# A change to a kernel

A Trainium2 kernel in Tile. Each change is traced through the code before it is run; then its result is given, and at the end why.

## The inputs

From the reference program:

~~~python
kernel_name = 'mk_xattn_ffn_d2_seqx_r4_82c9ed'
~~~

The reference program's inputs, by name, type and shape:

~~~text
x: float32 [16, 128, 512]
ctx_2048: float32 [16, 128, 512]
pos_BxS2: int32 [16, 128]
itok_BxS_4096_4607: int32 [16, 128]
L0_xattn_ln_w: float32 [512]
L0_xattn_ln_b: float32 [512]
L0_xattn_wq: float32 [2048, 512]
L0_xattn_wq_scale: float32 []
L0_xattn_q_in_scale: float32 [512]
L0_xattn_wqx: float32 [2048, 512]
L0_xattn_wqx_scale: float32 []
L0_xattn_qx_in_scale: float32 [512]
L0_xattn_wk: float32 [1024, 512]
L0_xattn_wk_scale: float32 []
L0_xattn_k_in_scale: float32 [512]
L0_xattn_wv: float32 [1024, 512]
L0_xattn_wv_scale: float32 []
L0_xattn_v_in_scale: float32 [512]
L0_xattn_w_kv_x: float32 [2048, 512]
L0_xattn_qln_w: float32 [128]
L0_xattn_qln_b: float32 [128]
L0_xattn_kln_w: float32 [128]
L0_xattn_kln_b: float32 [128]
L0_xattn_qxln_w: float32 [128]
L0_xattn_qxln_b: float32 [128]
L0_xattn_kxln_w: float32 [128]
L0_xattn_kxln_b: float32 [128]
L0_xattn_wproj: float32 [512, 4096]
L0_xattn_proj_w_scale: float32 []
L0_xattn_proj_in_scale: float32 []
L0_xattn_proj_smooth: float32 [4096]
L0_ffn_Wg: float32 [512, 8]
L0_ffn_w1: float32 [8, 512, 2048]
L0_ffn_w2: float32 [8, 2048, 512]
L1_xattn_Wq: float32 [2048, 512]
L1_xattn_Wk: float32 [512, 512]
L1_xattn_Wv: float32 [512, 512]
L1_xattn_Wo: float32 [512, 2048]
L1_xattn_q_norm_w: float32 [128]
L1_xattn_k_norm_w: float32 [128]
L1_ffn_router_w: float32 [8, 512]
L1_ffn_w1: float32 [8, 704, 512]
L1_ffn_w2: float32 [8, 512, 352]
~~~

## The kernel

This version passes the check below. Parts that the changes do not touch are left out, as marked.

~~~python
from contextlib import ExitStack
import numpy as np
import concourse.bass as bass
import concourse.tile as tile
from concourse import mybir
from concourse.masks import make_identity
from concourse._compat import with_exitstack
F32 = mybir.dt.float32
BF16 = mybir.dt.bfloat16
I32 = mybir.dt.int32
U32 = mybir.dt.uint32
U16 = mybir.dt.uint16
F32R = mybir.dt.float32r
AF = mybir.ActivationFunctionType
ALU = mybir.AluOpType
AX = mybir.AxisListType
PSUM = bass.MemoryType.PSUM
DRAM = bass.MemoryType.DRAM
P = 128
NB = 16
D = 512
NC = D // P
NH = 16
G0 = 8
G1 = 4
E = 8
SPAN = NB * P
CAP = 640
# ... lines 29 to 31 left out
W_UNITS = 28
RAW_BUFS = 3
NBLK1 = (2 * SPAN + E * (P - 1)) // P
FW1 = NC * 2 * FF1
FW = FW1 + 3 * D
FP8_MAX = 448.0
SCALE = float(np.float32(1.0 / np.sqrt(128.0)))
TWO_PI = float(2.0 * np.pi)
TWO_PI_A = 6.28125
TWO_PI_B = float(np.float32(TWO_PI - TWO_PI_A))
TWO_PI_C = float(TWO_PI - TWO_PI_A - TWO_PI_B)
ROUND = 12582912.0
V_LNW, V_LNB, V_INS, V_SMOOTH, V_QLN, V_SCALARS, V_END = 0, 4, 8, 24, 56, 64, 70
QLN_W, QLN_B, KLN_W, KLN_B, QXLN_W, QXLN_B, KXLN_W, KXLN_B = range(V_QLN, V_QLN + 8)
S_WQ, S_WK, S_WV, S_WQX, S_PROJ_W, S_PROJ_IN = range(V_SCALARS, V_SCALARS + 6)
class InOrder:
    def __init__(self, tc, engine):
        self.tc, self.engine = tc, engine
    def __getattr__(self, name):
        call = getattr(self.engine, name)
        def emit(*args, **kwargs):
            return self.tc.keep_in_program_order(call(*args, **kwargs))
        return emit
class Engines:
    def __init__(self, tc, nc):
        self.tensor, self.vector = InOrder(tc, nc.tensor), InOrder(tc, nc.vector)
        self.scalar, self.gpsimd = InOrder(tc, nc.scalar), InOrder(tc, nc.gpsimd)
        self.sync = nc.sync
class Ops:
    def __init__(self, nc, tc, const):
        self.nc, self.tc, self.uid = nc, tc, 0
        self.ident = self.t(const, [P, P], F32, "ident")
        make_identity(nc, self.ident)
        self.ones = self.t(const, [P, P], F32, "ones")
        nc.gpsimd.memset(self.ones, 1.0)
        self.before = self.t(const, [P, P], F32, "before")
        nc.gpsimd.affine_select(
            out=self.before, in_=self.ones, pattern=[[1, P]], compare_op=ALU.is_gt,
            fill=0.0, base=0, channel_multiplier=-1,
        )
        self.iota = self.t(const, [P, P], F32, "iota")
        nc.gpsimd.iota(
            self.iota, pattern=[[1, P]], base=0, channel_multiplier=0,
            allow_small_or_imprecise_dtypes=True,
        )
        self.tok = self.t(const, [P, NB], F32, "tok")
        nc.gpsimd.iota(
            self.tok, pattern=[[P, NB]], base=0, channel_multiplier=1,
            allow_small_or_imprecise_dtypes=True,
        )
        self.tok1 = self.t(const, [P, NB], F32, "tok1")
        nc.gpsimd.iota(
            self.tok1, pattern=[[P, NB]], base=1, channel_multiplier=1,
            allow_small_or_imprecise_dtypes=True,
        )
        self.mhalf = self.t(const, [P, 16], F32, "mhalf")
        nc.gpsimd.memset(self.mhalf, -0.5)
    def t(self, pool, shape, dt, tag, bufs=None):
        self.uid += 1
        return pool.tile(shape, dt, name=f"{tag}_{self.uid}", tag=tag, bufs=bufs)
    def rsqrt(self, out, in_):
        self.nc.gpsimd.tensor_tensor(out, in_, self.mhalf[:, : in_.shape[1]], ALU.pow)
    def ln_stats(self, pool, in_, eps):
        nc = self.nc
        st = self.t(pool, [P, 6], F32, "ln_st", 2)
        mv = self.t(pool, [P, 2], F32, "ln_mv", 2)
        nc.vector.bn_stats(st, in_)
        nc.vector.bn_aggr(mv, st)
        rs = self.t(pool, [P, 1], F32, "ln_rs", 2)
        nc.vector.tensor_scalar(rs, mv[:, 1:2], eps, None, ALU.add)
        return mv, rs
    def layernorm(self, pool, out, in_, eps):
        mv, rs = self.ln_stats(pool, in_, eps)
        self.rsqrt(rs, rs)
        self.nc.vector.tensor_scalar(out, in_, mv[:, 0:1], rs, ALU.subtract, ALU.mult)
    def transpose4(self, psum, in_, n=4):
        ps = self.t(psum, [P, n, P], F32, "tr")
        for c in range(n):
            self.nc.tensor.transpose(ps[:, c, :], in_[:, c * P : (c + 1) * P], self.ident)
        return ps
class Router:
    def __init__(self, ops, pool, x_dram, w, probs, hi_first, rows, turned):
        nc = ops.nc
        self.ops, self.pool, self.x_dram = ops, pool, x_dram
        self.w, self.probs, self.hi_first = w, probs, hi_first
        self.rows, self.turned = rows, turned
        t = ops.t
        self.macc = t(pool, [P, E], F32, "r_macc")
        nc.gpsimd.memset(self.macc, 0.0)
        self.table = t(pool, [P, 2 * P], F32, "r_table")
        nc.gpsimd.memset(self.table, 0.0)
        self.weight = t(pool, [P, NB, 2], F32, "r_weight")
        self.expert = t(pool, [P, NB, 2], F32, "r_expert")
        self.pos = t(pool, [P, NB, 2], F32, "r_pos")
        self.onehot = t(pool, [P, NB, 2, E], F32, "r_onehot")
        self.base = t(pool, [P, E], F32, "r_base")
        nc.vector.tensor_scalar(self.base, ops.iota[:, :E], float(SPAN), None, ALU.mult)
class Routing:
    def __init__(self, router, j, x, work, psum):
        self.r, self.j, self.x, self.work, self.psum = router, j, x, work, psum
    def tile(self, shape, dt, tag, bufs):
        return self.r.ops.t(self.work, shape, dt, tag, bufs)
    def stats(self):
        self.mv, self.rs = self.r.ops.ln_stats(self.work, self.x, 1e-5)
    def power(self):
        self.r.ops.rsqrt(self.rs, self.rs)
    def normed(self):
        nc, j = self.r.ops.nc, self.j
        self.xn = self.tile([P, D], F32, *self.r.rows)
        nc.vector.tensor_scalar(
            self.xn, self.x, self.mv[:, 0:1], self.rs, ALU.subtract, ALU.mult
        )
        nc.sync.dma_start(out=self.r.x_dram[j * P : (j + 1) * P, :], in_=self.xn)
    def turn(self):
        self.ps = self.r.ops.transpose4(self.psum, self.xn)
    def turned(self):
        self.xT = self.tile([P, NC, P], F32, *self.r.turned)
        self.r.ops.nc.scalar.copy(self.xT, self.ps)
    def logits(self):
        r = self.r
        self.pl = r.ops.t(self.psum, [P, D], F32, "mm")
        for c in range(NC):
            r.ops.nc.tensor.matmul(
                self.pl[:, :E], self.xT[:, c, :], r.w[:, c, :], start=(c == 0), stop=(c == NC - 1)
            )
    def top(self):
        nc = self.r.ops.nc
        self.v = self.tile([P, E], F32, "r_v", 2)
        self.mx = self.tile([P, E], F32, "r_mx", 2)
        self.s1 = self.tile([P, 4], F32, "r_s1", 2)
        if self.r.probs:
            nc.vector.tensor_reduce(self.s1[:, 0:1], self.pl[:, :E], AX.X, ALU.max, negate=True)
        else:
            nc.vector.tensor_copy(self.v, self.pl[:, :E])
            nc.vector.max(self.mx, self.v)
            nc.vector.tensor_scalar(self.s1[:, 0:1], self.mx[:, 0:1], -1.0, None, ALU.mult)
    def exps(self):
        nc, s1 = self.r.ops.nc, self.s1
        if self.r.probs:
            nc.scalar.activation(
                self.v, self.pl[:, :E], AF.Exp, bias=s1[:, 0:1], scale=1.0, accum_out=s1[:, 1:2]
            )
        else:
            nc.scalar.activation(
                s1[:, 1:2], self.mx[:, 1:2], AF.Exp, bias=s1[:, 0:1], scale=1.0
            )
    def choice(self):
# ... lines 179 to 190 left out
        ix = self.tile([P, E], U32, "r_ix", 2)
# ... lines 192 to 199 left out
        self.mask = self.tile([P, E], F32, "r_mask", 2)
        nc.vector.tensor_tensor(self.mask, oh[:, 0, :], oh[:, 1, :], ALU.add)
    def ranks(self):
        ops = self.r.ops
        self.pp = ops.t(self.psum, [P, D], F32, "mm")
        ops.nc.tensor.matmul(self.pp[:, :E], ops.before, self.mask, start=True, stop=False)
        ops.nc.tensor.matmul(self.pp[:, :E], ops.ones, self.r.macc, start=False, stop=True)
    def slots(self):
        r, j = self.r, self.j
# ... lines 209 to 211 left out
        slots = self.tile([P, E], F32, "r_slots", 2)
        nc.vector.tensor_tensor(slots, self.pp[:, :E], r.base, ALU.add)
        prod = self.tile([P, 2, E], F32, "r_prod", 2)
# ... lines 215 to 217 left out
        slot = self.tile([P, 2], F32, "r_slot", 2)
        nc.vector.tensor_reduce(slot, prod, AX.X, ALU.add)
        nc.vector.scalar_tensor_tensor(
            r.pos[:, j, :], ex, -float(SPAN), slot, ALU.mult, ALU.add
        )
        si = self.tile([P, 3, 2], I32, "r_si", 2)
# ... lines 224 to 226 left out
        self.lohi = self.tile([P, 2, 2], F32, "r_lohi", 2)
        nc.vector.tensor_copy(self.lohi, si[:, 1:3, :])
    def onehots(self):
# ... lines 230 to 232 left out
        self.one = self.tile([P, 2, P], F32, "r_one", 1)
        self.two = self.tile([P, 2, 2 * P], F32, "r_two", 1)
# ... lines 235 to 242 left out
    def entry(self):
        r = self.r
        self.pt = r.ops.t(self.psum, [P, D], F32, "mm")
        for k in range(2):
            r.ops.nc.tensor.matmul(
                self.pt[:, : 2 * P], self.one[:, k, :], self.two[:, k, :],
                start=(k == 0), stop=(k == 1),
            )
    def entered(self):
        r = self.r
        r.ops.nc.vector.tensor_tensor(r.table, r.table, self.pt[:, : 2 * P], ALU.add)
def project(ops, psum, xT, w, cols):
    ps = ops.t(psum, [P, D], F32, "mm")
    for c in range(NC):
        ops.nc.tensor.matmul(
            ps, xT[:, c, :], w[:, c, cols], start=(c == 0), stop=(c == NC - 1)
        )
    return ps
QUARTERS = ((1, 0), (1, 1), (0, 0), (0, 1))
KINDS = ("q", "k", "v", "qx")
MADE = (("qx",), ("k", "v"), ("q",), ())
WEIGHTS = ("k", "q0", "v", "q1", "p0", "p1")
BANKS0 = {"mm": 3, "tr": 2, "sc": 1, "pv": 1, "po": 1}
ORDER = (
    ("nm1", 4), ("cm0", 4), ("lnT", 1), ("kT", 2), ("trR", 6), ("ca0", 4), ("ln1", 0), ("po1", 5),
    ("trQ0", 2), ("qn1", 3), ("rxT", 6), ("ren", 8), ("trP0", 3), ("qT0", 2), ("rtb", 8),
    ("cs0", 4), ("rpl", 7), ("wmsk", 2), ("rl", 6), ("exp1", 4), ("Kp", 1), ("rsl", 7), ("Vp", 2),
    ("zmul", 1), ("xr", 5), ("lnp1", 0), ("wadd", 2), ("zclip", 1), ("sc0", 2), ("wsub", 2),
    ("rmx", 6), ("zmsk", 1), ("rex", 6), ("lnn1", 0), ("wmul", 1), ("sqK", 1), ("pn1", 4),
    ("rch", 6), ("trP1", 4), ("ln2", 0), ("zadd", 1), ("pT1", 4), ("nm0", 2), ("rn1", 5),
    ("rsK", 1), ("zsub", 1), ("exp0", 2), ("Qp1", 2), ("kn", 1), ("pv1", 4), ("rlh", 7),
    ("cy1", 4), ("Qp0", 1), ("lnp2", 0), ("pT0", 3), ("trQ1", 3), ("lnn2", 0), ("pn0", 2),
    ("cm1", 4), ("v", 2), ("sqQ0", 1), ("trX", 0), ("wclip", 1), ("rp1", 5), ("po0", 4),
    ("ca1", 4), ("rsQ0", 1), ("pv0", 3), ("rn2", 5), ("qT1", 3), ("trK", 1), ("cs1", 4),
    ("sc1", 3), ("cy0", 3), ("qn0", 1), ("sqQ1", 2), ("rsQ1", 2),
)
STEP_NAMES = {
    "rn1": "stats", "rp1": "power", "rn2": "normed", "trR": "turn", "rxT": "turned",
    "rl": "logits", "rmx": "top", "rex": "exps", "rch": "choice", "rpl": "ranks",
    "rsl": "slots", "rlh": "onehots", "ren": "entry", "rtb": "entered",
}
def first_head(quarter):
    half, part = QUARTERS[quarter]
    return half * NH + part * 8
def flat(a):
    return a.rearrange("p c t -> p (c t)")
def heads(a):
    return a.rearrange("p (h d) -> p h d", d=P)
class Layer0:
    def __init__(self, ops, args, x_dram, vec, router, small, wpool, work, dram, banks):
        nc, t = ops.nc, ops.t
        self.ops, self.args, self.x_dram, self.vec, self.router = ops, args, x_dram, vec, router
        self.wpool, self.work, self.banks = wpool, work, banks
        self.kept = {
            kind: [t(dram, [P, D], F32, f"kept_{kind}{b}") for b in range(NB)]
            for kind in ("lnT", *KINDS)
        }
        self.rin = t(small, [P, 16], F32, "rin")
        nc.vector.reciprocal(self.rin, vec[:, V_INS : V_INS + 16])
        self.rsm = t(small, [P, 32], F32, "rsm")
        nc.vector.reciprocal(self.rsm, vec[:, V_SMOOTH : V_SMOOTH + 32])
        self.ws2 = t(small, [P, 4], F32, "ws2")
        nc.vector.scalar_tensor_tensor(
            self.ws2, vec[:, S_WQ : S_WQ + 4], 1.0 / P, vec[:, S_WQ : S_WQ + 4], ALU.mult, ALU.mult
        )
        self.pscale = t(small, [P, 1], F32, "pscale")
        nc.vector.tensor_tensor(
            self.pscale, vec[:, S_PROJ_W : S_PROJ_W + 1], vec[:, S_PROJ_IN : S_PROJ_IN + 1],
            ALU.mult,
        )
        self.lw = t(small, [P, 8], F32, "lw")
        for i, (col, scale, by) in enumerate((
            (QLN_W, S_WQ, SCALE), (QLN_B, None, SCALE), (KLN_W, S_WK, 1.0), (KLN_B, None, 1.0),
            (QXLN_W, S_WQX, SCALE), (QXLN_B, None, SCALE), (KXLN_W, None, 1.0),
            (KXLN_B, None, 1.0),
        )):
            s = 1.0 if scale is None else vec[:, scale : scale + 1]
            nc.vector.tensor_scalar(
                self.lw[:, i : i + 1], vec[:, col : col + 1], s, by, ALU.mult, ALU.mult
            )
        self.w = {}
        self.units = W_UNITS
        self.todo = [(q, what) for q in range(4) for what in WEIGHTS]
        self.pieces = [p for q, what in self.todo for p in self.pieces_of(q, what)]
        self.begun, self.finished = [], set()
        self.at = [{} for _ in range(4 * NB)]
    def is_pair(self, quarter, what):
        return QUARTERS[quarter][0] == 0 or what not in ("k", "v")
    def pieces_of(self, quarter, what):
        n = NC if self.is_pair(quarter, what) else NC // 2
        return [(quarter, what, i) for i in range(n)]
    def source(self, quarter, what):
        half, part = QUARTERS[quarter]
        a = self.args
        if what in ("k", "v"):
            if half == 0:
                return a["w" + what], slice(part * D, (part + 1) * D), 0, 1 + "kv".index(what)
            at = (0 if what == "k" else G0 * P) + part * D
            return a["wkvx"], slice(at, at + D), 0, None
        i = int(what[1])
        if what[0] == "q":
            at = part * 2 * D + i * D
            return (a["wq"], slice(at, at + D), 0, 0) if half == 0 else (
                a["wqx"], slice(at, at + D), 0, 3
            )
        return a["wproj"], slice(0, D), first_head(quarter) + 4 * i, None
    def mean(self, w):
        nc = self.ops.nc
        m = self.ops.t(self.wpool, [P, 4], F32, "mean", 3)
        nc.vector.tensor_reduce(m, heads(w), AX.X, ALU.add)
        nc.vector.tensor_scalar(m, m, 1.0 / P, None, ALU.mult)
        return m
    def centre(self, w, m):
        self.ops.nc.gpsimd.tensor_tensor(
            heads(w), heads(w), m.unsqueeze(2).to_broadcast([P, 4, P]), ALU.subtract
        )
    def prepare(self, quarter, what, i):
        ops, nc, t = self.ops, self.ops.nc, self.ops.t
        src, cols, row, ins = self.source(quarter, what)
        made = {}
        if not self.is_pair(quarter, what):
            w = t(self.wpool, [P, 2, D], F32, "w", W_UNITS)
            self.w[quarter, what, i] = w
            nc.sync.dma_start(out=w, in_=src[:, 2 * i : 2 * i + 2, cols])
            calls = [lambda: None]
            if what == "k":
                for c in range(2):
                    calls.append(lambda c=c: made.update({c: self.mean(w[:, c, :])}))
                for c in range(2):
                    calls.append(lambda c=c: self.centre(w[:, c, :], made[c]))
            return calls
        raw = t(self.wpool, [P, D], F32, "raw", RAW_BUFS)
        nc.sync.dma_start(out=raw, in_=src[:, row + i, cols])
        def cut():
            made["cut"] = t(self.wpool, [P, D], F32, "cut", 2)
            nc.vector.tensor_scalar(
                made["cut"].bitcast(U32), raw.bitcast(U32), 12, 12, ALU.logical_shift_right,
                ALU.logical_shift_left,
            )
        def halves():
            w = self.w[quarter, what, i] = t(self.wpool, [P, 2, D], F32R, "w", W_UNITS)
            nc.scalar.copy(w[:, 0, :], made["cut"])
            nc.gpsimd.tensor_tensor(w[:, 1, :], raw, made["cut"], ALU.subtract)
        calls = [lambda: None]
        if ins is not None:
            at = V_INS + 4 * ins + i
            s = self.vec[:, at : at + 1]
            calls.append(lambda: nc.scalar.activation(raw, raw, AF.Copy, scale=s))
        if what[0] in "qk":
            calls.append(lambda: made.update(m=self.mean(raw)))
            calls.append(lambda: self.centre(raw, made["m"]))
        return calls + [cut, halves]
    def weight_step(self):
        if self.pieces and len(self.begun) < RAW_BUFS and self.units:
            self.units -= 1
            piece = self.pieces.pop(0)
            self.begun.append((piece, self.prepare(*piece)))
        if self.begun:
            piece, calls = self.begun.pop(0)
            calls.pop(0)()
            if calls:
                self.begun.append((piece, calls))
            else:
                self.finished.add(piece)
    def weight(self, quarter, what):
        pieces = self.pieces_of(quarter, what)
        while not all(p in self.finished for p in pieces):
            assert self.begun or self.units
            self.weight_step()
        return [self.w[p] for p in pieces]
    def used(self, n, what):
        quarter, b = divmod(n, NB)
        if b == NB - 1:
            self.units += len(self.pieces_of(quarter, what))
    def project(self, n, xT, what):
        quarter = n // NB
        ops, nc = self.ops, self.ops.nc
        ps = ops.t(self.banks, [P, D], F32, "mm")
        pair = self.is_pair(quarter, what)
        ws = [(u, i) for u in self.weight(quarter, what) for i in range(2)]
        for at, (u, i) in enumerate(ws):
            c = at // 2 if pair else at
            nc.tensor.matmul(
                ps, xT[:, c, :], u[:, i, :], start=(at == 0), stop=(at == len(ws) - 1)
            )
        self.used(n, what)
        return ps
    def squares(self, ps):
        nc, t = self.ops.nc, self.ops.t
        sq = t(self.work, [P, P], F32, "hn_sq", 2)
        ss = t(self.work, [P, 4], F32, "hn_ss", 4)
        for h in range(4):
            nc.scalar.activation(
                sq, ps[:, h * P : (h + 1) * P], AF.Square, accum_out=ss[:, h : h + 1]
            )
        return ss
    def head_rsqrt(self, ss, ws2):
        rs = self.ops.t(self.work, [P, 4], F32, "hn_rs", 4)
        self.ops.nc.gpsimd.tensor_scalar(rs, ss, ws2, 1e-5, ALU.mult, ALU.add)
        self.ops.rsqrt(rs, rs)
        return rs
    def head_scale(self, ps, rs, tag):
        out = self.ops.t(self.work, [P, D], F32, tag, 1 if tag == "kn" else 2)
        self.ops.nc.vector.tensor_tensor(
            heads(out), heads(ps), rs.unsqueeze(2).to_broadcast([P, 4, P]), ALU.mult
        )
        return out
    def affine(self, pt, col, tag, bufs):
        out = self.ops.t(self.work, [P, 4, P], F32, tag, bufs)
        self.ops.nc.scalar.activation(
            out, pt, AF.Identity, bias=self.lw[:, col + 1 : col + 2],
            scale=self.lw[:, col : col + 1],
        )
        return out
    def grid(self, y):
        nc = self.ops.nc
        m = self.ops.t(self.work, [P, 4, P], BF16, "q_m", 2)
        nc.vector.tensor_scalar(m.bitcast(U16), y.bitcast(U16), 0x7FFF, None, ALU.bitwise_and)
        nc.vector.tensor_scalar(m, m, 1.5 * 2.0**-6, 2.0**20, ALU.max, ALU.mult)
        return m
    def on_grid(self, engine, y, m):
        c = self.ops.t(self.work, [P, 4, P], F32, "q_c", 2)
        engine.tensor_tensor(c, y, m, ALU.add)
        return c
    def load(self, n):
        ops, nc, t, work, s = self.ops, self.ops.nc, self.ops.t, self.work, self.at[n]
        quarter, b = divmod(n, NB)
# ... lines 470 to 478 left out
        if quarter in (1, 2):
            s["lnT"] = t(work, [P, NC, P], F32, "lnT", 2)
            nc.sync.dma_start(out=flat(s["lnT"]), in_=self.kept["lnT"][b])
        if quarter in (1, 3):
            s["xq"] = t(work, [P, NC, P], F32R, "xq", 3)
            self.fetch("q" if quarter == 3 else "qx", b, s["xq"])
    def load_v(self, n):
        ops, t, s = self.ops, self.ops.t, self.at[n]
        quarter, b = divmod(n, NB)
        if QUARTERS[quarter][0] == 1:
            s["xv"] = t(self.work, [P, NC, P], F32, "xv", 2)
            ops.nc.sync.dma_start(out=s["xv"], in_=self.args["ctxT"][b])
        else:
            s["xv"] = t(self.work, [P, NC, P], F32R, "xv", 2)
            self.fetch("v", b, s["xv"])
    def load_x(self, n):
        quarter, b = divmod(n, NB)
        x = self.at[n]["xr"] = self.ops.t(self.work, [P, D], F32, "xr", 3)
        old = self.args["x"][b * P : (b + 1) * P, :] if quarter == 0 else self.x_dram[b]
        self.ops.nc.sync.dma_start(out=x, in_=old)
    def fetch(self, kind, b, out):
        self.ops.nc.sync.dma_start(out=flat(out).bitcast(F32), in_=self.kept[kind][b])
    def step(self, name, n):
        ops, nc, t, work = self.ops, self.ops.nc, self.ops.t, self.work
        quarter, b = divmod(n, NB)
        half = QUARTERS[quarter][0]
        s = self.at[n]
        if name in STEP_NAMES:
            if quarter == 3:
                if name == "rn1":
                    s["job"] = Routing(self.router, b, s["xr"], work, self.banks)
                getattr(s["job"], STEP_NAMES[name])()
            return
# ... lines 512 to 547 left out
        elif name == "xr":
            x = s["xr"]
            nc.vector.scalar_tensor_tensor(x, s["po"], self.pscale, x, ALU.mult, ALU.add)
            nc.sync.dma_start(out=self.x_dram[b], in_=x)
    def norm_step(self, name, b, s):
        ops, nc, t, vec, x = self.ops, self.ops.nc, self.ops.t, self.vec, s["x"]
        what = name[2:]
        if what in ("1", "2"):
            s["mv"], s["rs"] = ops.ln_stats(self.work, x, 1e-5)
        elif what in ("p1", "p2"):
            ops.rsqrt(s["rs"], s["rs"])
        elif what in ("n1", "n2"):
            nc.vector.tensor_scalar(x, x, s["mv"][:, 0:1], s["rs"], ALU.subtract, ALU.mult)
        elif name == "trX":
            s["x_tr"] = ops.transpose4(self.banks, x)
        else:
            lnT = s["lnT"] = t(self.work, [P, NC, P], F32, "lnT", 2)
            for c in range(NC):
                nc.scalar.activation(
                    lnT[:, c, :], s["x_tr"][:, c, :], AF.Identity,
                    bias=vec[:, V_LNB + c : V_LNB + c + 1],
                    scale=vec[:, V_LNW + c : V_LNW + c + 1],
                )
            nc.sync.dma_start(out=self.kept["lnT"][b], in_=flat(lnT))
    def made_step(self, what, kind, b, s):
        ops, nc, t, work = self.ops, self.ops.nc, self.ops.t, self.work
# ... lines 574 to 593 left out
    def chunk_step(self, name, c, n, s):
        ops, nc, t, work = self.ops, self.ops.nc, self.ops.t, self.work
        quarter = n // NB
# ... lines 597 to 606 left out
        elif name == "trQ":
            s["q_tr", c] = ops.transpose4(self.banks, s["qn", c])
        elif name == "qT":
            s["qT", c] = self.affine(s["q_tr", c], 0 if half == 0 else 4, "qT", 1)
        elif name == "sc":
            sc = s["sc", c] = t(self.banks, [P, 4, P], F32, "sc")
            for h in range(4):
                nc.tensor.matmul(
                    sc[:, h, :], s["qT", c][:, h, :], s["kT"][:, 2 * c + h // 2, :],
                    start=True, stop=True,
                )
        elif name == "nm":
            nm = s["nm", c] = t(work, [P, 4], F32, "sm_nm", 2)
            nc.vector.tensor_reduce(nm, s["sc", c], AX.X, ALU.max, negate=True)
        elif name == "exp":
            p = s["p", c] = t(work, [P, 4, P], F32, "p", 2)
            ss = s["ss", c] = t(work, [P, 4], F32, "sm_ss", 2)
            for h in range(4):
                nc.scalar.activation(
                    p[:, h, :], s["sc", c][:, h, :], AF.Exp, bias=s["nm", c][:, h : h + 1],
                    scale=1.0, accum_out=ss[:, h : h + 1],
                )
        elif name == "pn":
# ... lines 630 to 633 left out
        elif name == "trP":
            s["p_tr", c] = ops.transpose4(self.banks, flat(s["p", c]))
        elif name == "pT":
            pT = s["pT", c] = t(work, [P, 4, P], F32, "pT", 1)
            nc.scalar.copy(pT, s["p_tr", c])
        elif name == "pv":
            pv = s["pv", c] = t(self.banks, [P, 4, P], F32, "pv")
            for g in range(2):
                nc.tensor.matmul(
                    pv[:, 2 * g : 2 * g + 2, :], s["v"][:, (2 * c + g) * P : (2 * c + g + 1) * P],
                    s["pT", c][:, 2 * g : 2 * g + 2, :], start=True, stop=True,
                )
        elif name == "cy":
            y = s["cy", c] = t(work, [P, 4, P], BF16, "c_y", 2)
            h0 = first_head(quarter) + 4 * c
            nc.vector.tensor_tensor(
                y, s["pv", c], self.rsm[:, h0 : h0 + 4].unsqueeze(2).to_broadcast([P, 4, P]),
                ALU.mult,
            )
        elif name == "cm":
            y = s["cy", c]
            nc.vector.tensor_scalar(y, y, FP8_MAX, -FP8_MAX, ALU.min, ALU.max)
            s["cm", c] = self.grid(y)
        elif name == "ca":
            s["cc", c] = self.on_grid(nc.vector, s["cy", c], s["cm", c])
        elif name == "cs":
            cq = s["cq", c] = t(work, [P, 4, P], F32R, "cq", 2)
            nc.vector.tensor_tensor(cq, s["cc", c], s["cm", c], ALU.subtract)
        elif name == "po":
            if c == 0:
                s["po"] = t(self.banks, [P, D], F32, "po")
            ws = self.weight(quarter, f"p{c}")
            for h in range(4):
                for i in range(2):
                    nc.tensor.matmul(
                        s["po"], s["cq", c][:, h, :], ws[h][:, i, :],
                        start=(c == 0 and h == 0 and i == 0), stop=(c == 1 and h == 3 and i == 1),
                    )
            self.used(n, f"p{c}")
    def run(self):
        lags = {name: lag for name, lag in ORDER}
        count = 0
        for period in range(4 * NB + max(lags.values())):
            for call, lag in (
                (self.load, 0), (self.load_v, lags["Vp"] - 1), (self.load_x, lags["xr"] - 1),
            ):
                if 0 <= period - lag < 4 * NB:
                    call(period - lag)
            for i, (name, lag) in enumerate(ORDER):
                if 0 <= period - lag < 4 * NB:
                    self.step(name, period - lag)
                count += 1
                if count % 3 == 0 and (period % NB < 7 or count % 2 == 0):
                    self.weight_step()
            for n in range(period - max(lags.values()) + 1):
                self.at[n].clear()
def layer0_attention(ops, tc, args, x_dram, vec, router):
    with ExitStack() as ctx:
        small = ctx.enter_context(tc.tile_pool(name="a_small", bufs=1))
        wpool = ctx.enter_context(tc.tile_pool(name="a_w", bufs=1))
        work = ctx.enter_context(tc.tile_pool(name="a_work", bufs=1))
        dram = ctx.enter_context(tc.tile_pool(name="a_dram", bufs=1, space=DRAM))
        psum = ctx.enter_context(tc.tile_pool(name="a_ps", bufs=1, space=PSUM))
        class Banks:
            def tile(self, shape, dt, name, tag, bufs=None):
                return psum.tile(shape, dt, name=name, tag=tag, bufs=BANKS0[tag])
        scheduled, ops.nc = ops.nc, Engines(tc, ops.nc)
        Layer0(ops, args, x_dram, vec, router, small, wpool, work, dram, Banks()).run()
        ops.nc = scheduled
def gather(ops, out, table, index):
    ops.nc.gpsimd.indirect_dma_start(
        out=out, out_offset=None, in_=table,
        in_offset=bass.IndirectOffsetOnAxis(ap=index, axis=0),
    )
def scatter_add(ops, table, index, in_):
    ops.nc.gpsimd.indirect_dma_start(
        out=table, out_offset=bass.IndirectOffsetOnAxis(ap=index, axis=0), in_=in_,
        in_offset=None, compute_op=ALU.add,
    )
def slot_rows(ops, pool, tokens, n):
    nc, t = ops.nc, ops.t
    ids = t(pool, [P, n], F32, "e_ids")
    nc.vector.tensor_scalar(ids, tokens, -1.0, None, ALU.add)
    source = t(pool, [P, n], I32, "e_source")
    nc.vector.tensor_scalar(source, ids, 0.0, None, ALU.max)
    behind = t(pool, [P, 1], F32, "e_behind")
    nc.vector.tensor_scalar(behind, ops.tok[:, 0:1], float(SPAN + 1), None, ALU.add)
    empty = t(pool, [P, n], F32, "e_empty")
    nc.vector.tensor_scalar(empty, ids, 0.0, behind, ALU.is_lt, ALU.mult)
    target = t(pool, [P, n], I32, "e_target")
    nc.vector.tensor_tensor(target, ids, empty, ALU.add)
    return source, target
def rows_behind(ops, pool, table):
    zero = ops.t(pool, [P, D], F32, "e_zero")
    ops.nc.gpsimd.memset(zero, 0.0)
    ops.nc.sync.dma_start(out=table[SPAN:, :], in_=zero)
def rope_tables(ops, args, pool, nw, rope_dram):
    nc, t = ops.nc, ops.t
    H = P // 2
    posi = t(pool, [P, 2, NB], I32, "posi")
    nc.sync.dma_start(out=posi, in_=args["pos"])
    inv = t(pool, [P, H], F32, "inv")
# ... lines 736 to 767 left out
class Experts0:
    SLICES = FF0 // P
    GROUP = 4
    FULL = NBLK0 - 1
    def __init__(self, ops, tc, args, router, x_dram, sum_dram, work, psum):
        self.plain, self.tc = ops.nc, tc
        ops.nc = Engines(tc, ops.nc)
        self.ops, self.args, self.work, self.psum = ops, args, work, psum
        self.x_dram, self.sum_dram = x_dram, sum_dram
        self.table = router.table
        self.source, self.target = slot_rows(ops, work, self.table[:, :P], P)
        rows_behind(ops, work, sum_dram)
        self.xT, self.g, self.w, self.h, self.rest, self.outs = {}, {}, {}, {}, {}, {}
        self.h_last = ops.t(psum, [P, self.GROUP, P], F32, "hl")
        self.o_last = ops.t(psum, [P, D], F32, "ol")
        ops.nc.vector.memset(self.h_last, 0.0)
        ops.nc.vector.memset(self.o_last, 0.0)
        used = ops.t(work, [P, E], I32, "used")
        last = self.table[:, :P].rearrange("p (e b) -> p e b", e=E)[:, :, self.FULL]
        ops.nc.vector.tensor_scalar(used, last, 0.0, None, ALU.is_gt)
        loads, self.used = self.plain.values_load_multi_w_load_instructions(
            used[0:1, :], engines=(mybir.EngineType.PE,), min_val=0, max_val=1,
            skip_runtime_bounds_check_because="it is the result of a comparison",
        )
        for i in loads:
            tc.keep_in_program_order(i)
    def column(self, e, b):
        return e * (SPAN // P) + b
    def fetch(self, e, b):
        g = self.g[e, b] = self.ops.t(self.work, [P, D], F32, "g", 4)
        col = self.column(e, b)
        gather(self.ops, g, self.x_dram, self.source[:, col : col + 1])
    def turn(self, e, b):
        if b == 0:
            self.xT[e] = self.ops.t(self.work, [P, NC, CAP], F32, "xT", 2)
        ps = self.ops.transpose4(self.psum, self.g.pop((e, b)))
        self.ops.nc.vector.tensor_copy(self.xT[e][:, :, b * P : (b + 1) * P], ps)
    def weights(self, e, f):
        nc, t = self.ops.nc, self.ops.t
        w1 = t(self.work, [P, NC, 256], F32, "w1", 4)
        nc.sync.dma_start(out=w1, in_=self.args["f0_w1"][e, f])
        w2 = t(self.work, [P, 2, D], F32, "w2", 6)
        nc.sync.dma_start(out=w2, in_=self.args["f0_w2"][e, f])
        self.w[e, f] = w1, w2
    def inner(self, ps, e, k, s):
        w1, at = self.w[e, k // 2][0], k % 2 * P
        for c in range(NC):
            self.ops.nc.tensor.matmul(
                ps, w1[:, c, at : at + P], self.xT[e][:, c, s],
                start=(c == 0), stop=(c == NC - 1),
            )
    def outer(self, out, e, k, hT):
        w2 = self.w[e, k // 2][1]
        self.ops.nc.tensor.matmul(
            out, hT, w2[:, k % 2, :], start=(k == 0), stop=(k == self.SLICES - 1)
        )
    def first(self, e, k):
        n = self.FULL * P
        if k % 2 == 0:
            self.weights(e, k // 2)
        ps = self.ops.t(self.psum, [P, n], F32, "h")
        self.inner(ps, e, k, slice(0, n))
        hT = self.h[e, k] = self.ops.t(self.work, [P, n], F32, "hT", 3)
        self.ops.nc.scalar.activation(hT, ps, AF.Relu)
    def second(self, e, k):
        if k == 0:
            self.outs[e] = [self.ops.t(self.psum, [P, D], F32, f"o{b}") for b in range(self.FULL)]
        hT = self.h.pop((e, k))
        for b, out in enumerate(self.outs[e]):
            self.outer(out, e, k, hT[:, b * P : (b + 1) * P])
            if k == self.SLICES - 1:
                self.result(e, b, out)
    def last(self, e, group, before):
# ... lines 841 to 853 left out
        else:
            self.result(e, self.FULL, self.o_last)
    def result(self, e, b, out):
        nc = self.ops.nc
        y = self.ops.t(self.work, [P, D], F32, "y", 5)
        col = self.column(e, b)
        weight = self.table[:, P + col : P + col + 1]
        if b % 2:
            nc.vector.tensor_scalar(y, out, weight, None, ALU.mult)
        else:
            nc.scalar.activation(y, out, AF.Copy, scale=weight)
        scatter_add(self.ops, self.sum_dram, self.target[:, col : col + 1], y)
    def run(self, extra):
        for b in range(NBLK0):
            self.fetch(0, b)
            self.turn(0, b)
        groups = self.SLICES // self.GROUP
        steps = [(e, k) for e in range(E) for k in range(self.SLICES)]
        for i, (e, k) in enumerate(steps):
            self.first(e, k)
            if i:
                self.second(*steps[i - 1])
            group, at = divmod(k, self.GROUP)
            if at == self.GROUP - 1:
                self.last(e, group, group - 1 if group else None)
            if e and k == 0:
                self.last(e - 1, None, groups - 1)
            if e + 1 < E and k % 2 == 0:
                b = k // 2 - 2
                if 0 <= b + 2 < NBLK0:
                    self.fetch(e + 1, b + 2)
                if 0 <= b < NBLK0:
                    self.turn(e + 1, b)
            if i >= 4 and extra:
                extra.pop(0)()
        self.second(*steps[-1])
        self.last(E - 1, None, groups - 1)
        self.ops.nc = self.plain
def layer0_experts(ops, tc, args, router, x_dram, sum_dram, extra):
    with ExitStack() as ctx:
        work = ctx.enter_context(tc.tile_pool(name="b_work", bufs=1))
        psum = ctx.enter_context(tc.tile_pool(name="b_ps", bufs=1, space=PSUM))
        Experts0(ops, tc, args, router, x_dram, sum_dram, work, psum).run(extra(work))
# ... lines 897 to 918 left out
class Layer1:
    def __init__(self, ops, args, x_rows, w, rope_dram, router, out, work, banks):
        self.ops, self.args, self.x_rows, self.rope_dram = ops, args, x_rows, rope_dram
        self.wq, self.wk, self.wv, self.wo = w
        self.router, self.out, self.work, self.banks = router, out, work, banks
        self.at = [{} for _ in range(NB)]
    def load_first(self, b):
        t, nc, s = self.ops.t, self.ops.nc, self.at[b]
        s["cT"] = t(self.work, [P, NC, P], F32, "cT", 2)
        nc.sync.dma_start(out=s["cT"], in_=self.args["ctxT"][b])
        s["rp"] = t(self.work, [P, 3, 2, P], F32, "rp", 3)
        nc.sync.dma_start(out=s["rp"].rearrange("p i s h -> p (i s h)"), in_=self.rope_dram[b])
    def load_x(self, b, tag, bufs):
        s = self.at[b]
        s[tag] = self.ops.t(self.work, [P, D], F32, tag, bufs)
        self.ops.nc.sync.dma_start(out=s[tag], in_=self.x_rows[b])
# ... lines 935 to 949 left out
        ops, nc, t = self.ops, self.ops.nc, self.ops.t
# ... lines 951 to 966 left out
            nc.vector.tensor_tensor(s["xr"], s["xr"], s["po"], ALU.add)
            nc.sync.dma_start(out=self.out[b * P : (b + 1) * P, :], in_=s["xr"])
    def rotation(self, name, s, key, i):
        ops, nc, t, work = self.ops, self.ops.nc, self.ops.t, self.work
        H = P // 2
# ... lines 972 to 1007 left out
        ops, nc, t = self.ops, self.ops.nc, self.ops.t
# ... lines 1009 to 1025 left out
    def query_step(self, name, c, s):
        ops = self.ops
        if name == "p":
            s["ps", c] = project(ops, self.banks, s["hT"], self.wq, slice(c * D, (c + 1) * D))
        elif name == "T":
            s["qT", c] = ops.t(self.work, [P, 4, P], F32, "qT", 2)
            ops.nc.scalar.copy(s["qT", c], s["tr", c])
        else:
            self.rotation(name, s, c, 2)
    def chunk_step(self, name, c, b, s):
        ops, nc, t, work = self.ops, self.ops.nc, self.ops.t, self.work
        what, i = name[:2], int(name[2]) if len(name) > 2 else 0
# ... lines 1038 to 1084 left out
        else:
            if c == 0:
                s["po"] = t(self.banks, [P, D], F32, "po")
            for h in range(4):
# ... lines 1089 to 1091 left out
                )
    def run(self):
        lags = dict(ORDER1)
        last = max(lags.values())
        for period in range(NB + last):
            for b, call in (
                (period - lags["Kp0"] + 1, self.load_first),
                (period - lags["xr"] + 1, lambda b: self.load_x(b, "xr", 3)),
            ):
                if 0 <= b < NB:
                    call(b)
            for name, lag in ORDER1:
                if 0 <= period - lag < NB:
                    self.step(name, period - lag)
            if period >= last:
                self.at[period - last].clear()
def layer1_attention(ops, tc, args, x_rows, w, rope_dram, router, out):
    with ExitStack() as ctx:
        work = ctx.enter_context(tc.tile_pool(name="c_work", bufs=1))
        psum2 = ctx.enter_context(tc.tile_pool(name="c_ps", bufs=2, space=PSUM))
        psum1 = ctx.enter_context(tc.tile_pool(name="c_ps1", bufs=1, space=PSUM))
        class Banks:
            def tile(self, shape, dt, name, tag, bufs=None):
                pool = psum1 if tag in ("pv", "po") else psum2
                return pool.tile(shape, dt, name=name, tag=tag)
        scheduled, ops.nc = ops.nc, Engines(tc, ops.nc)
        Layer1(ops, args, x_rows, w, rope_dram, router, out, work, Banks()).run()
        ops.nc = scheduled
class Blocks1:
    def __init__(self, ops, tc, args, router, x_dram, out, small, work, psum):
        self.ops, self.tc, self.args, self.router = ops, tc, args, router
        self.x_dram, self.out, self.work, self.psum = x_dram, out, work, psum
        nc, t = ops.nc, ops.t
        self.w = t(small, [P, E, FW], F32, "e_w")
        for e in range(E):
            rows = slice(e * P, (e + 1) * P)
            nc.sync.dma_start(out=self.w[:, e, :FW1], in_=args["f1_w1"][rows, :])
            nc.sync.dma_start(out=self.w[:, e, FW1:], in_=args["f1_w2"][rows, :])
        rows_behind(ops, small, out)
        self.tables(small)
        self.at = [{} for _ in range(NBLK1)]
    def tables(self, small):
        ops, nc, t, router = self.ops, self.ops.nc, self.ops.t, self.router
        iota = ops.iota
# ... lines 1136 to 1188 left out
    def gather(self, j, s):
        s["g"] = self.ops.t(self.work, [P, D], F32, "g", 4)
        gather(self.ops, s["g"], self.x_dram, self.source[:, j : j + 1])
    def register(self, j, s):
        last = min(j, E - 1)
        loads, values = self.plain.values_load_multi_w_load_instructions(
            self.col[0:1, j : j + 1], engines=(mybir.EngineType.PE,), min_val=0,
            max_val=last * FW,
            skip_runtime_bounds_check_because="block j is of one of the first j + 1 experts",
        )
        for i in loads:
            self.tc.keep_in_program_order(i)
        s["col"] = values[0]
        s["w"] = self.w[:, : last + 1, :].rearrange("p e f -> p (e f)")
    def columns(self, s, k, at, n):
        return s["w"][:k, bass.ds(s["col"] + at, n)]
    def turn(self, j, s):
        s["x_tr"] = self.ops.transpose4(self.psum, s["g"])
    def turned(self, j, s):
        s["xT"] = self.ops.t(self.work, [P, NC, P], F32, "xT", 2)
        self.ops.nc.vector.tensor_copy(s["xT"], s["x_tr"])
    def first(self, j, s, k):
        ps = s["h", k] = self.ops.t(self.psum, [P, FF1], F32, f"h{k}")
        for c in range(NC):
            self.ops.nc.tensor.matmul(
                ps, s["xT"][:, c, :], self.columns(s, P, (2 * c + k) * FF1, FF1),
                start=(c == 0), stop=(c == NC - 1),
            )
    def gate(self, j, s):
        s["act"] = self.ops.t(self.work, [P, FF1], F32, "act", 2)
        self.ops.nc.scalar.activation(s["act"], s["h", 0], AF.Silu)
    def product(self, j, s):
        self.ops.nc.vector.scalar_tensor_tensor(
            s["act"], s["act"], self.weight[:, j : j + 1], s["h", 1], ALU.mult, ALU.mult
        )
    def turn_act(self, j, s):
        py = s["a_tr"] = self.ops.t(self.psum, [P, 4, P], F32, "tr")
        for c, n in enumerate((P, P, FF1 - 2 * P)):
            self.ops.nc.tensor.transpose(
                py[:n, c, :], s["act"][:, c * P : c * P + n], self.ops.ident
            )
    def turned_act(self, j, s):
        nc, rest = self.ops.nc, FF1 - 2 * P
        s["aT"] = self.ops.t(self.work, [P, 3, P], F32, "aT", 2)
        nc.scalar.copy(s["aT"][:, 0:2, :], s["a_tr"][:, 0:2, :])
        nc.vector.tensor_copy(s["aT"][:rest, 2, :], s["a_tr"][:rest, 2, :])
    def second(self, j, s):
        s["po"] = self.ops.t(self.psum, [P, D], F32, "po")
        for c, n in enumerate((P, P, FF1 - 2 * P)):
            self.ops.nc.tensor.matmul(
                s["po"], s["aT"][:n, c, :], self.columns(s, n, FW1 + c * D, D),
                start=(c == 0), stop=(c == 2),
            )
    def result(self, j, s):
        s["y"] = self.ops.t(self.work, [P, D], F32, "y", 3)
        self.ops.nc.scalar.copy(s["y"], s["po"])
    def add(self, j, s):
        scatter_add(self.ops, self.out, self.target[:, j : j + 1], s["y"])
    def run(self):
        self.plain, self.ops.nc = self.ops.nc, Engines(self.tc, self.ops.nc)
        order = (
            (self.gather, 0), (self.register, 2), (self.first, 3, 0), (self.turn_act, 4),
            (self.turned_act, 4), (self.gate, 3), (self.first, 3, 1), (self.product, 3),
            (self.turn, 2), (self.turned, 2), (self.second, 4), (self.result, 4), (self.add, 4),
        )
        for period in range(NBLK1 + 4):
            for step, lag, *more in order:
                j = period - lag
                if 0 <= j < NBLK1:
                    step(j, self.at[j], *more)
        self.ops.nc = self.plain
def layer1_experts(ops, tc, args, router, x_dram, out):
    with ExitStack() as ctx:
        small = ctx.enter_context(tc.tile_pool(name="d_small", bufs=1))
        work = ctx.enter_context(tc.tile_pool(name="d_work", bufs=1))
        psum = ctx.enter_context(tc.tile_pool(name="d_ps", bufs=2, space=PSUM))
        Blocks1(ops, tc, args, router, x_dram, out, small, work, psum).run()
@with_exitstack
def xattn_moe_two_layers(ctx: ExitStack, tc: tile.TileContext, args, out):
    nc = tc.nc
    const = ctx.enter_context(tc.tile_pool(name="const", bufs=1))
    dram = ctx.enter_context(tc.tile_pool(name="dram", bufs=1, space=DRAM))
    ops = Ops(nc, tc, const)
    t = ops.t
    vec = t(const, [P, V_END], F32, "vec")
# ... lines 1274 to 1281 left out
    x_dram = t(dram, [SPAN + P, D], F32, "x_dram")
    x_rows = [x_dram[b * P : (b + 1) * P, :] for b in range(NB)]
    rope_dram = [t(dram, [P, 6 * P], F32, f"rope{b}") for b in range(NB)]
    rpool0 = ctx.enter_context(tc.tile_pool(name="r0", bufs=1))
    rpool1 = ctx.enter_context(tc.tile_pool(name="r1", bufs=1))
# ... lines 1287 to 1289 left out
    with tc.tile_pool(name="c_w", bufs=1) as wpool:
# ... lines 1291 to 1294 left out
        def ahead(work):
            loads = [(wk, args["Wk"]), (wv, args["Wv"])]
            for c in range(4):
                s = slice(c * D, (c + 1) * D)
                loads.append((wq[:, :, s], args["Wq"][:, :, s]))
            for c in range(4):
                h = slice(4 * c, 4 * c + 4)
                loads.append((wo[:, h, :], args["Wo"][:, h, :]))
            calls = rope_tables(ops, args, work, nw, rope_dram)
            return calls + [lambda a=a: nc.sync.dma_start(out=a[0], in_=a[1]) for a in loads]
# ... lines 1305 to 1311 left out
    def rows(w):
        return f(w.T.reshape(w.shape[1] // P, P, w.shape[0]).transpose(1, 0, 2))
    def cols(v):
        return v.reshape(-1, P).T
    vec = [cols(i["L0_xattn_ln_w"]), cols(i["L0_xattn_ln_b"])]
# ... lines 1317 to 1356 left out
def kernel(**inputs):
# ... lines 1358 to 1361 left out
    args = {
        k: nc.dram_tensor(f"in_{k}", a.shape, mybir.dt.from_np(a.dtype), kind="ExternalInput").ap()
        for k, a in arrays.items()
    }
    out = nc.dram_tensor("out_x", (SPAN + P, D), F32, kind="ExternalOutput").ap()
# ... lines 1367 to 1371 left out
~~~

## The check

Each version is built for the chip and then run in the instruction-level simulator with its race detector on. The run must end, and the outputs must be finite and agree with the reference within bounds. A version can fail by a data race, a semaphore race, a deadlock, NaN or inf, wrong values, a read of memory that it has not written, or a refusal by the build. The simulator fills memory that was never written with NaN and refuses most reads of bytes that still belong to an earlier tile. Tile gives a tile its slot at its first write; tiles of one tag take their slots in the order in which the code first writes them, while other ready work may be reordered; a deadlock over slots is found when the kernel is built.

## Change 1, to the kernel above

~~~diff
--- before.py
+++ after.py
@@ -289,7 +289,9 @@
 def heads(a):
     return a.rearrange("p (h d) -> p h d", d=P)
 class Layer0:
-    def __init__(self, ops, args, x_dram, vec, router, small, wpool, work, dram, banks):
+    def __init__(self, ops, tc, args, x_dram, vec, router, small, wpool, work, dram, banks):
+        self.plain, self.tc = ops.nc, tc
+        ops.nc = Engines(tc, ops.nc)
         nc, t = ops.nc, ops.t
         self.ops, self.args, self.x_dram, self.vec, self.router = ops, args, x_dram, vec, router
         self.wpool, self.work, self.banks = wpool, work, banks
@@ -325,6 +327,7 @@
         self.todo = [(q, what) for q in range(4) for what in WEIGHTS]
         self.pieces = [p for q, what in self.todo for p in self.pieces_of(q, what)]
         self.begun, self.finished = [], set()
+        self.low, self.any_low = {}, {}
         self.at = [{} for _ in range(4 * NB)]
     def is_pair(self, quarter, what):
         return QUARTERS[quarter][0] == 0 or what not in ("k", "v")
@@ -391,7 +394,36 @@
         if what[0] in "qk":
             calls.append(lambda: made.update(m=self.mean(raw)))
             calls.append(lambda: self.centre(raw, made["m"]))
-        return calls + [cut, halves]
+        calls += [cut, halves]
+        if what[0] == "p":
+            calls += self.find_low(quarter, what, i, made)
+        return calls
+    def find_low(self, quarter, what, i, made):
+        ops, nc, t, key = self.ops, self.ops.nc, self.ops.t, (quarter, what)
+        def add():
+            if i == 0:
+                self.low[key] = t(self.wpool, [P, NC], F32, "low", 2)
+            nc.scalar.activation(
+                made["cut"], self.w[quarter, what, i][:, 1, :].bitcast(F32), AF.Abs,
+                accum_out=self.low[key][:, i : i + 1],
+            )
+        def total():
+            made["ps"] = t(self.banks, [P, D], F32, "mm")
+            nc.tensor.matmul(made["ps"][:, :NC], ops.ones, self.low[key], start=True, stop=True)
+        def say():
+            made["sum"] = t(self.wpool, [P, 1], F32, "low_sum", 2)
+            nc.vector.tensor_reduce(made["sum"], made["ps"][:, :NC], AX.X, ALU.add)
+            made["any"] = t(self.wpool, [P, 1], I32, "low_any", 2)
+            nc.vector.tensor_scalar(made["any"], made["sum"], 0.0, None, ALU.not_equal)
+        def register():
+            loads, values = self.plain.values_load_multi_w_load_instructions(
+                made["any"][0:1, :], engines=(mybir.EngineType.PE,), min_val=0, max_val=1,
+                skip_runtime_bounds_check_because="it is the result of a comparison",
+            )
+            for load in loads:
+                self.tc.keep_in_program_order(load)
+            self.any_low[key] = values[0]
+        return [add] if i < NC - 1 else [add, total, say, register]
     def weight_step(self):
         if self.pieces and len(self.begun) < RAW_BUFS and self.units:
             self.units -= 1
@@ -663,12 +695,17 @@
             if c == 0:
                 s["po"] = t(self.banks, [P, D], F32, "po")
             ws = self.weight(quarter, f"p{c}")
-            for h in range(4):
-                for i in range(2):
-                    nc.tensor.matmul(
-                        s["po"], s["cq", c][:, h, :], ws[h][:, i, :],
-                        start=(c == 0 and h == 0 and i == 0), stop=(c == 1 and h == 3 and i == 1),
-                    )
+            def add(h, i):
+                nc.tensor.matmul(
+                    s["po"], s["cq", c][:, h, :], ws[h][:, i, :],
+                    start=(c == 0 and h == 0 and i == 0), stop=(c == 1 and h == 3 and i == 0),
+                )
+            add(0, 0)
+            with self.tc.If(self.any_low[quarter, f"p{c}"]):
+                for h in range(4):
+                    add(h, 1)
+            for h in range(1, 4):
+                add(h, 0)
             self.used(n, f"p{c}")
     def run(self):
         lags = {name: lag for name, lag in ORDER}
@@ -687,6 +724,7 @@
                     self.weight_step()
             for n in range(period - max(lags.values()) + 1):
                 self.at[n].clear()
+        self.ops.nc = self.plain
 def layer0_attention(ops, tc, args, x_dram, vec, router):
     with ExitStack() as ctx:
         small = ctx.enter_context(tc.tile_pool(name="a_small", bufs=1))
@@ -697,9 +735,7 @@
         class Banks:
             def tile(self, shape, dt, name, tag, bufs=None):
                 return psum.tile(shape, dt, name=name, tag=tag, bufs=BANKS0[tag])
-        scheduled, ops.nc = ops.nc, Engines(tc, ops.nc)
-        Layer0(ops, args, x_dram, vec, router, small, wpool, work, dram, Banks()).run()
-        ops.nc = scheduled
+        Layer0(ops, tc, args, x_dram, vec, router, small, wpool, work, dram, Banks()).run()
 def gather(ops, out, table, index):
     ops.nc.gpsimd.indirect_dma_start(
         out=out, out_offset=None, in_=table,
~~~

### Trace

1. The diff, hunk by hunk.
   - `Layer0.__init__` takes `tc`, stores the plain engines and installs `Engines`, which keeps tensor, vector, scalar and gpsimd calls in program order.
   - New dicts `low` and `any_low`.
   - `prepare`: p pieces get `add` after `cut, halves`. Piece i = 3 also gets `total, say, register`. New tags are `low`, `low_sum` and `low_any` (2 each); `total` takes one more PSUM `mm` tile; `add` writes into the `cut` tile (tag `cut`, 2 slots).
   - `po`: the matmuls with i = 1 go inside `tc.If`, and `stop` moves to i == 0.
   - `run` and `layer0_attention`: the engine swap is relocated.

2. Is `any_low` set before `po` reads it? A piece enters `finished` only when its call list is empty, hence after `register`, and `po` calls `self.weight(...)` first. It is set. Columns 0 to 3 of `low` are each written before `total`, because the FIFO runs equal prefixes and earlier pieces start earlier. Closed.

3. Are the values kept? If the summed |low| is zero, the skipped matmuls add zero. The opening `add(0, 0)` carries start and the last `add(3, 0)` of c = 1 carries stop. The Trainium skill's PSUM page says that last_mm has no observable effect and that the first matmul clears the bits, so the order inside the group is harmless. Operands: ScalarE reads and writes SBUF in `add`, and VectorE reads PSUM in `say`; both are legal. Closed. How the kernel already uses `If`, in `last`, is left out.

4. Does `mm` (3 slots) run out? ORDER has 77 entries: Kp is 21st, Vp 23rd, Qp1 48th, kn 49th, Qp0 53rd, v 60th, qn0 75th; qn1 is 10th, one period later. A `total` after entry 51 sees Vp and Qp1 live and takes the third slot. Qp0 then waits on the PE until v or `say`. The printed vector and scalar work up to entry 60 (pT0, for example) needs no PE result issued after Qp0. Nothing is found here from the printed lines; parts of the v and pn steps are left out.

5. Does `cut` (2 slots) run out? A tile was formerly live from `cut` to `halves`. `add` now writes it again, so its release comes after `add`, one full rotation later, with RAW_BUFS = 3 pieces rotating. If three p pieces stand in adjacent phases, the call order is cut A, cut B, cut C, halves A, halves B, halves C, add A. Cut C would need A's slot. Whether that alignment occurs needs the queue by hand.

6. Quarter 0 (piece:calls left). Near its end the queue gives p0_2 cut at step 70, p0_3 cut at 74, p1_0 cut at 75 and p0_2 add at 76. The third cut waits only for the very next weight step, and the entries between (ca1, rsQ0, pv0) issue no ScalarE work in period 2. No cycle.

7. Quarter 1, period 17. p0_1 cut after entry 35, p0_2 cut after 41, p0_3 cut after 47, p0_1 add after 53. p0_3's halves come after 56, behind that add. Here p0_3 is one call late, so the slot frees. No cycle.

8. Quarter 2. All 28 units are in use as period 32 begins. Returned units: Kp of n = 31 gives 2 (period 32, entry 21), Qp0 gives 4 (entry 53), Vp gives 2 (period 33, entry 23), Qp1 gives 4 (period 33, entry 48). Period % 16 is 0, 1, 2, so a weight step runs at every third count.
   - Period 32: v0 and v1 run out by entry 44. v2, v3, q1_0 and q1_1 start at 53, 56, 59 and 74.
   - Period 33 steps fall after entries 3, 6, 9 and so on. q1_2 starts at 24, q1_3 at 30, p0_0 at 48 (3 units left). p0_0 cuts at 63, q1_2 at 66, q1_3 at 69; p0_0 halves at 72, q1_2 halves at 75. q1_3's cut can take the slot q1_2 frees at 75, and the printed scalar and gpsimd calls up to there do not depend on vector work after 69.
   - The queue is then [q1_3:1, p0_0:1] with 3 units.

9. Period 34 starts at count 2618, which is 2 modulo 3, so steps fall after entries 1, 4, 7 and so on.
   - 1: p0_1 starts, q1_3 halves. Queue [p0_0:1, p0_1:4].
   - 4: p0_2 starts, p0_0 add. Queue [p0_1:4, p0_2:4].
   - 7: p0_3 starts (7 calls), p0_1 first call. Queue [p0_2:4, p0_3:7, p0_1:3].
   - 10 and 13: first calls of p0_2 and p0_3. Queue [p0_1:3, p0_2:3, p0_3:6].
   - 16: cut p0_1. 19: cut p0_2. 22: cut p0_3.
   - 25: halves p0_1. 28: halves p0_2. 31: halves p0_3.
   - 34: add p0_1.
   This is exactly the alignment of step 5.

10. Follow it. Cut p0_3 on vector needs a `cut` slot; both belong to p0_1 and p0_2. Earlier users (q1_3, p0_0) are finished, so no third slot exists. p0_1's tile is released after its `add`, `nc.scalar.activation(made["cut"], ...)`. ScalarE must first issue halves p0_3, `nc.scalar.copy(w[:, 0, :], made["cut"])`, because `InOrder` pins scalar calls to program order. That copy reads the tile cut p0_3 has not written. So cut p0_3 waits for add p0_1, add p0_1 sits behind halves p0_3, and halves p0_3 waits for cut p0_3. add p0_2, still later, cannot help.

11. Could the previous version have had the same cycle? There p0_1's slot came free after its own halves, which precede halves p0_3 on scalar, so that cycle did not exist. The extended life of `cut` makes it.

12. Weighing: values, registers and the new operands trace clean, and `mm` shows no cycle in the printed lines. The `cut` cycle in period 34 rests only on printed calls and pinned order, so it holds on every schedule, and a slot cycle is found when the kernel is built. The forecast is a deadlock over the two `cut` slots.

Verdict before the run: it deadlocks (chance of passing: 6 in 100).

### Result

The version deadlocked.

~~~text
DeadlockException: Deadlock detected!
Tile xr_2449_8108 (needed by I-8109, InstDMACopy from kernel.py::530) is waiting for a slot of tag 'xr' of pool 'a_work' (bufs=3); all of that tag's slots are held by xr_2242_7393, xr_2318_7651, xr_2388_7893.
Tile lnT_2447_8104 (needed by I-8105, InstDMACopy from kernel.py::513) is waiting for a slot of tag 'lnT' of pool 'a_work' (bufs=2); all of that tag's slots are held by lnT_2316_7647, lnT_2386_7889.
Tile xk_2446_8102 (needed by I-8103, InstDMACopy from kernel.py::532) is waiting for a slot of tag 'xk' of pool 'a_work' (bufs=2); all of that tag's slots are held by xk_2315_7645, xk_2385_7887.
Tile cut_2338_7718 (needed by I-7719, InstTensorScalarPtr from kernel.py::53) is waiting for a slot of tag 'cut' of pool 'a_w' (bufs=2); all of that tag's slots are held by cut_2333_7699, cut_2334_7701.
Tile raw_2437_8077 (needed by I-8078, InstDMACopy from kernel.py::378) is waiting for a slot of tag 'raw' of pool 'a_w' (bufs=3); all of that tag's slots are held by raw_2327_7672, raw_2429_8056, raw_2433_8066.
Tile xv_2448_8106 (needed by I-8107, InstDMACopy from kernel.py::532) is waiting for a slot of tag 'xv' of pool 'a_work' (bufs=2); all of that tag's slots are held by xv_2317_7649, xv_2387_7891.
If the tiles on a line above must be live at the same time, raise bufs= for their tag or give some of them another tag.
  line 1403, in kernel: with tile.TileContext(nc) as tc:
~~~

## Trying a fix

Steps 9 and 10 found this: cut_2338_7718 is p0_3's, and cut_2333_7699 and cut_2334_7701 are p0_1's and p0_2's, kept by `add`. The repair must end `cut` at `halves`; `raw` serves as scratch, since three slots match at most three begun pieces.

~~~diff
--- before.py
+++ after.py
@@ -397,7 +397,7 @@
         calls += [cut, halves]
         if what[0] == "p":
-            calls += self.find_low(quarter, what, i, made)
+            calls += self.find_low(quarter, what, i, made, raw)
         return calls
-    def find_low(self, quarter, what, i, made):
+    def find_low(self, quarter, what, i, made, raw):
         ops, nc, t, key = self.ops, self.ops.nc, self.ops.t, (quarter, what)
         def add():
@@ -405,5 +405,5 @@
                 self.low[key] = t(self.wpool, [P, NC], F32, "low", 2)
             nc.scalar.activation(
-                made["cut"], self.w[quarter, what, i][:, 1, :].bitcast(F32), AF.Abs,
+                raw, self.w[quarter, what, i][:, 1, :].bitcast(F32), AF.Abs,
                 accum_out=self.low[key][:, i : i + 1],
             )
~~~

`cut` again lives only from `cut` to `halves`, as in the passing version. `raw` now lives until `add`, but a fourth piece begins only after one has finished, so its load waits for earlier calls alone. No space is added. Left are faults hidden so far: `total` may take the third `mm` slot after Qp0, waiting for v at entry 60, and the `If` has not yet run. Those risks look moderate. Chance of passing: 77 in 100.

The patched version passed the check.

The run confirms that the slot cycle is gone and that the version builds and gives right values; the patched version was not run on a chip. The patch cures the fault for the check. All of the change stays, and `If` keeps its place. What it gives up is early reuse of `raw`: the next load into that slot also waits for `add`. The feared wait over `mm` stopped nothing. The sentence before the run that the repair must end `cut` at `halves` was too strict: the message also names raising `bufs=`, and a third `cut` slot would match the at most three begun pieces as `raw` does. Whether that third slot fits in SBUF was not tried.

## Why change 1 failed

A slot is reused only after its tile's release, as the message shows, and `InOrder` keeps scalar calls in program order, as the code shows. Before the change a `cut` tile ended at its own `halves`, which stands on scalar before the `halves` of every piece cut later. That order protected the two slots. For `raw`, `len(self.begun) < RAW_BUFS` gives the like protection.

On a chip. The build stops while the instructions are being ordered, so no program exists and nothing reaches a chip.

The trace in hindsight. The forecast was right. Steps 9 and 10 decided it: the queue `[p0_1:3, p0_2:3, p0_3:6]` gives three cuts, then three halves, then the first `add` of the three. The message settles step 5's question. It lists no `mm` tile, so step 4's doubt, which rested partly on left-out lines, was not what stopped this build, and the patched version passed with `total` unchanged. The trace named no second fault, and the run showed none.

To carry over. When a new call reads or writes a rotating tile after what was its last use, run the emission queue by hand until the tile's new last use, and compare its slots with the pieces cut before that use on engines kept in program order.
